# A change to a kernel

A Trainium2 kernel in Tile. Each change is traced through the code before it is run; then its result is given, and at the end why.

## The kernel

This version passes the check below. Parts that the changes do not touch are left out, as marked.

~~~python
import math
from contextlib import ExitStack
import concourse.bass as bass
import concourse.tile as tile
from concourse import mybir
from concourse.masks import make_identity
from concourse._compat import with_exitstack
F32 = mybir.dt.float32
BF16 = mybir.dt.bfloat16
I32 = mybir.dt.int32
AF = mybir.ActivationFunctionType
ALU = mybir.AluOpType
AX = mybir.AxisListType
PSUM = bass.MemoryType.PSUM
P = 128
B, S, D = 2, 256, 256
NT = 4
S2 = 4096
NKC = S2 // P
NEG = -1e20
@with_exitstack
def tile_perceiver(ctx: ExitStack, tc: tile.TileContext, t):
    nc = tc.nc
    def pool(es, name, bufs, space=None):
        kw = {} if space is None else {"space": space}
        return es.enter_context(tc.tile_pool(name=name, bufs=bufs, **kw))
    cst = pool(ctx, "cst", 1)
    until_xattn = ExitStack()
    big = pool(until_xattn, "big", 1)
    turn = [0]
    def evac(out, in_):
# ... lines 32 to 34 left out
        else:
            nc.scalar.copy(out, in_)
    def bcast(ap, n):
        return ap.unsqueeze(len(ap.shape)).to_broadcast(list(ap.shape) + [n])
    x = cst.tile([P, NT, D], F32, name="x")
    xn = cst.tile([P, NT, D], F32, name="xn")
    xnT = cst.tile([P, 2, NT * P], F32, name="xnT")
    nc.sync.dma_start(x, t["x"].rearrange("b (q p) d -> p (b q) d", p=P))
    V = big.tile([P, B * NKC, 16 * 17 + 16], F32, name="V")
    Vh = V[:, :, 0 : 16 * 17].rearrange("p n (h w) -> p n h w", w=17)
    nc.gpsimd.memset(V[:, :, 16 * 17 :], 0.0)
    for n in range(0, B * NKC, 32):
        nc.gpsimd.memset(Vh[:, n : n + 32, :, 16:17], 1.0)
    ident = cst.tile([P, P], F32, name="ident")
    make_identity(nc, ident)
    identb = cst.tile([P, P], BF16, name="identb")
    nc.vector.tensor_copy(identb, ident)
    eps = cst.tile([P, 1], F32, name="eps")
    nc.gpsimd.memset(eps, 1e-5)
    ones = cst.tile([P, P], F32, name="ones")
    nc.gpsimd.memset(ones, 1.0)
    upper = cst.tile([P, P], F32, name="upper")
    nc.gpsimd.affine_select(
        out=upper, in_=ones, compare_op=ALU.is_ge, fill=0.0, base=0,
        pattern=[[1, P]], channel_multiplier=-1,
    )
    falling = cst.tile([P, 16], F32, name="falling")
    nc.gpsimd.iota(falling, pattern=[[-1, 16]], base=16, channel_multiplier=0, allow_small_or_imprecise_dtypes=True)
    def layernorm_stats(mv, sm, tt):
        st = sm.tile([P, 6], F32, name="st", bufs=2)
        nc.vector.bn_stats(st, x[:, tt, :])
        nc.vector.bn_aggr(mv[:, tt, :], st)
    def layernorm_T(es, tag, scale_rows=None, mv=None):
        sm = pool(es, f"ln_{tag}", 1)
        pt = pool(es, f"lnp_{tag}", 2, PSUM)
        if mv is None:
            mv = sm.tile([P, NT, 2], F32, name="mv")
            for tt in range(NT):
                layernorm_stats(mv, sm, tt)
        rstd = sm.tile([P, NT], F32, name="rstd")
        nc.scalar.activation(rstd, mv[:, :, 1], AF.Sqrt, bias=eps)
        nc.vector.reciprocal(rstd, rstd)
        for tt in range(NT):
            nc.vector.tensor_scalar(
                xn[:, tt, :], x[:, tt, :], mv[:, tt, 0:1], rstd[:, tt : tt + 1],
                op0=ALU.subtract, op1=ALU.mult,
            )
            if scale_rows is not None:
                nc.vector.tensor_scalar_mul(xn[:, tt, :], xn[:, tt, :], scale_rows[:, tt % 2 : tt % 2 + 1])
        transpose_tokens(pt, xnT, xn)
    def transpose_tokens(pt, dst, src, name="ps_t"):
        for k in range(2):
            ps = pt.tile([P, NT * P], F32, name=name)
            for tt in range(NT):
                nc.tensor.transpose(
                    ps[:, tt * P : (tt + 1) * P], src[:, tt, k * P : (k + 1) * P], ident
                )
            evac(dst[:, k, :], ps)
# ... lines 93 to 99 stand in the diff
            nc.vector.reduce_max(top, v, axis=AX.X)
            nc.vector.tensor_tensor(s, v, bcast(top, n), ALU.is_equal)
            nc.vector.tensor_tensor(s, s, rank, ALU.mult)
            nc.vector.reduce_max(top, s, axis=AX.X)
# ... lines 104 to 116 stand in the diff
            nc.sync.dma_start(
                ct, t["ctxT"][e].rearrange("(k p) f -> p k f", p=P)[:, :, fb * FB : (fb + 1) * FB]
            )
            n0 = e * NKC + fb * (FB // P)
            cn = ctp.tile([P, FB // P, D], F32, name="cn")
            nc.sync.dma_start(
                cn,
                t["ctx"][e, fb * FB : (fb + 1) * FB, :].rearrange("(n p) d -> p n d", p=P),
            )
            for j in range(FB // P):
                nc.gpsimd.tensor_copy(Vh[:, n0 + j, :, 0:16], cn[:, j, :].rearrange("p (h w) -> p h w", w=16))
            return ct, cn
        cts = {(0, 0): load_ctx(0, 0)}
        with ExitStack() as es1:
            layernorm_T(es1, "a")
        pp = pool(es, "ph", 3, PSUM)
        pa = pool(es, "pacc", 2, PSUM)
# ... lines 134 to 137 left out
        for j, at, n in ((0, 0, "DQ"), (0, 64, "DQ"), (1, 0, "DKV"), (1, 64, "KR")):
            nc.gpsimd.dma_start(
                w1[:, j, :, at : at + 32], t[f"L0_attn_W_{n}"].rearrange("(k p) c -> p k c", p=P)
            )
            nc.gpsimd.dma_start(b1[at : at + 32, j : j + 1], t[f"L0_attn_b_{n}"].unsqueeze(1))
        nc.vector.memset(b1[32:33, :], 1.0)
        nc.vector.memset(b1[96:97, 0:1], 1.0)
        bDKV = wm.tile([P, 32], F32, name="bDKV")
        nc.gpsimd.dma_start(bDKV, t["L0_attn_b_DKV"].partition_broadcast(P))
        wO = wm.tile([P, 8, D], F32, name="wO")
        nc.gpsimd.dma_start(wO, t["L0_attn_W_O"].rearrange("(h p) c -> p h c", p=P))
        wup = wm.tile([33, 3, 1024], F32, name="wup")
        for j, n in enumerate(("UQ", "UK", "UV")):
            nc.gpsimd.dma_start(wup[0:32, j, :], t[f"L0_attn_W_{n}"])
            nc.gpsimd.dma_start(wup[32:33, j, :], t[f"L0_attn_b_{n}"].unsqueeze(0))
        wqr = wm.tile([33, 256], F32, name="wqr")
        nc.gpsimd.dma_start(wqr[0:32, :], t["L0_attn_W_QR"])
        nc.gpsimd.dma_start(wqr[32:33, :], t["L0_attn_b_QR"].unsqueeze(0))
        up = wm.tile([P, 3, 8, 64], F32, name="up")
        nc.vector.memset(up, 0.0)
        M = wm.tile([96, 8, 64], F32, name="M")
        nc.vector.memset(M, 0.0)
        N4 = wm.tile([P, 2, D], F32, name="N4")
        bO = wm.tile([P, D], F32, name="bO")
        nc.gpsimd.dma_start(bO, t["L0_attn_b_O"].partition_broadcast(P))
        def mla_weights(pp):
            for j in range(3):
                pw = pp.tile([P, 2, D], F32, name="ph")
                pv = pw.rearrange("p a b -> p (a b)").rearrange("p (h c) -> p h c", c=64)
                for h in range(8):
                    nc.tensor.transpose(pv[:, h, 0:33], wup[:, j, h * P : (h + 1) * P], ident[0:33, 0:33])
                evac(up[:, j, :, 0:33], pv[:, :, 0:33])
            pm = pp.tile([P, 2, D], F32, name="ph")
            pmv = pm.rearrange("p a b -> p (a b)").rearrange("p (h c) -> p h c", c=64)
            for h in range(8):
                nc.tensor.matmul(
                    pmv[0:33, h, :], lhsT=up[:, 1, h, 0:33], rhs=up[:, 0, h, :], start=True, stop=True
                )
            for h in range(8):
                nc.tensor.matmul(
                    pmv[64:96, h, 0:33], lhsT=wqr[:, h * 32 : (h + 1) * 32], rhs=ident[0:33, 0:33],
                    start=True, stop=True,
                )
            nc.vector.tensor_copy(M[0:33], pmv[0:33])
            nc.scalar.copy(M[64:96, :, 0:33], pmv[64:96, :, 0:33])
            pn = pp.tile([P, 2, D], F32, name="ph")
            for h in range(8):
                j = h % 4
                nc.tensor.matmul(
                    pn[32 * j : 32 * j + 32, h // 4, :], lhsT=up[:, 2, h, 0:32], rhs=wO[:, h, :],
                    start=True, stop=True,
                )
            nc.vector.tensor_copy(N4, pn)
            rows = ctp.tile([P, 2, FB], F32, name="ct")[:, 0, :].rearrange("p (h q) -> p h q", q=P)
            nc.scalar.copy(rows, bcast(up[:, 2, :, 32], P))
            pb = pp.tile([P, 2, D], F32, name="ph")
# ... lines 194 to 199 stand in the diff
            for j in range(2):
                for qb in range(2):
                    nc.tensor.matmul(
                        acc[e][qb],
                        lhsT=g[:, j, qb * P : (qb + 1) * P],
                        rhs=cn[:, fc % 8 + j, :],
                        start=(fc + j == 0),
                        stop=(fc + j == NKC - 1),
                    )
            if fc + 2 == NKC:
                for qb in range(2):
                    xs = x[:, e * 2 + qb, :]
                    nc.vector.tensor_add(xs, acc[e][qb], xs)
        waiting = None
        for e, fc in pairs:
            fb = fc // 8
            if fc % 8 == 0:
                nxt = (e, fb + 1) if fb + 1 < 4 else (e + 1, 0)
                if nxt[0] < B:
                    cts[nxt] = load_ctx(*nxt)
            if fc == 0:
                acc[e] = [pa.tile([P, D], F32, name=f"acc{qb}") for qb in range(2)]
            ct, cn = cts[(e, fb)]
            ph = pp.tile([P, 2, D], F32, name="ph")
            for j in range(2):
                for k in range(2):
                    f0 = (fc % 8 + j) * P
                    nc.tensor.matmul(
                        ph[:, j, :], lhsT=ct[:, k, f0 : f0 + P], rhs=xnT[:, k, e * D : (e + 1) * D],
                        start=(k == 0), stop=(k == 1),
                    )
            g = gp.tile([P, 2, D], F32, name="g")
            nc.scalar.activation(g, ph, AF.Gelu_apprx_tanh)
# ... lines 233 to 239 stand in the diff
            layernorm_T(es1, "b")
        wk = pool(es, "mla", 1)
        wk2 = pool(es, "mla2", 2)
        p_sc = pool(es, "mla_s", 4, PSUM)
        p_t = pool(es, "mla_t", 2, PSUM)
        p_u = pool(es, "mla_u", 1, PSUM)
        p_j = pool(es, "mla_j", 1, PSUM)
        scale = 1.0 / math.sqrt(128 + 32)
        cq = wk.tile([P, NT * P], F32, name="cq")
        ck_ = wk.tile([P, NT * P], F32, name="ck_")
        nc.gpsimd.memset(cq[96:128, :], 0.0)
        for j, (dst, m) in enumerate(((ck_, 96), (cq, 97))):
            jj = 1 - j
            pc = p_sc.tile([P, 512], F32, name="sc")
            for k in range(2):
                nc.tensor.matmul(
                    pc[0:m, :], lhsT=w1[:, jj, k, 0:m], rhs=xnT[:, k, :], start=(k == 0), stop=(k == 1)
                )
            nc.vector.tensor_scalar_add(dst[0:m, :], pc[0:m, :], b1[0:m, jj : jj + 1])
        ckv = wk.tile([P, NT, 32], F32, name="ckv")
        pk = p_j.tile([P, NT, 32], F32, name="pj")
        for tt in range(NT):
            for k in range(2):
                nc.tensor.matmul(
                    pk[:, tt, :], lhsT=xnT[:, k, tt * P : (tt + 1) * P], rhs=w1[:, 1, k, 0:32],
                    start=(k == 0), stop=(k == 1),
                )
        nc.vector.tensor_add(ckv, pk, bDKV.unsqueeze(1).to_broadcast([P, NT, 32]))
        G = wk.tile([P, 4, NT * P], F32, name="G")
        def keys_of(p):
            pg = p_sc.tile([P, 512], F32, name="sc")
            for j in range(2):
                nc.tensor.matmul(
                    pg[64 * j : 64 * j + 64, :], lhsT=M[:, 2 * p + j, :], rhs=ck_[0:96, :], start=True, stop=True
                )
            nc.scalar.copy(G[:, p, :], pg)
        def scores(b, p):
            scs = [p_sc.tile([P, 2, S], F32, name="sc") for _ in range(2)]
            for qb in range(2):
                for j in range(2):
                    q0 = b * S + qb * P
                    nc.tensor.matmul(
                        scs[j][:, qb, :], lhsT=cq[64 * j : 64 * j + 64, q0 : q0 + P],
                        rhs=G[64 * j : 64 * j + 64, p, b * S : (b + 1) * S], start=True, stop=True,
                    )
            prs = []
            for j in range(2):
                sc = scs[j]
                mx = wk2.tile([P, 2], F32, name="mx")
                nc.vector.reduce_max(mx, sc, axis=AX.X)
                nc.vector.tensor_scalar_mul(mx, mx, -scale)
                pr = wk2.tile([P, 2, S], F32, name="pr", bufs=4)
                den = wk2.tile([P, 2], F32, name="den")
                for qb in range(2):
                    nc.scalar.activation(
                        pr[:, qb, :], sc[:, qb, :], AF.Exp, bias=mx[:, qb : qb + 1], scale=scale,
                        accum_out=den[:, qb : qb + 1],
                    )
                nc.vector.reciprocal(den, den)
                nc.vector.tensor_tensor(pr, pr, bcast(den, S), ALU.mult)
# ... lines 300 to 302 left out
        uT = wk.tile([P, B, 2, S], F32, name="uT")
        def values(b, p, prs):
            grp = p // 2
            if p % 2 == 0:
                pus[b, grp] = p_u.tile([P, S], F32, name="pu")
            pu = pus[b, grp]
            prTs = []
            for j in range(2):
                pT = p_t.tile([P, 2, S], F32, name="pT")
                for kb in range(2):
                    for qb in range(2):
                        nc.tensor.transpose(
                            pT[:, kb, qb * P : (qb + 1) * P], prs[j][:, qb, kb * P : (kb + 1) * P], ident
                        )
                prT = wk2.tile([P, 2, S], F32, name="prT", bufs=4)
                nc.scalar.copy(prT, pT)
                prTs.append(prT)
            for kb in range(2):
                for j in range(2):
                    r = 32 * ((p % 2) * 2 + j)
                    nc.tensor.matmul(
                        pu[r : r + 32, :], lhsT=ckv[:, 2 * b + kb, :], rhs=prTs[j][:, kb, :],
                        start=(kb == 0), stop=(kb == 1),
                    )
            if p % 2:
                nc.vector.tensor_copy(uT[:, b, grp, :], pu)
        def project_out(b):
            for qb in range(2):
                tt = b * 2 + qb
                px = p_j.tile([P, D], F32, name="pj")
                for grp in range(2):
                    nc.tensor.matmul(
                        px, lhsT=uT[:, b, grp, qb * P : (qb + 1) * P], rhs=N4[:, grp, :],
                        start=(grp == 0), stop=(grp == 1),
                    )
                nc.vector.tensor_add(x[:, tt, :], px, x[:, tt, :])
        for tt in range(NT):
            nc.vector.tensor_add(x[:, tt, :], x[:, tt, :], bO)
        keys_of(0)
        held = None
        for b in range(B):
            for p in range(4):
                prs = scores(b, p)
                if b == 0 and p + 1 < 4:
                    keys_of(p + 1)
                if held:
                    values(*held)
                    if held[1] == 3:
                        project_out(held[0])
                held = (b, p, prs)
# ... lines 353 to 379 stand in the diff
            nc.sync.dma_start(wg, srcs[0].rearrange("(k p) f -> p k f", p=P))
            nc.sync.dma_start(wu, srcs[1].rearrange("(k p) f -> p k f", p=P))
# ... lines 382 to 398 stand in the diff
                    pl[:, tt, :], lhsT=xnT[:, k, tt * P : (tt + 1) * P], rhs=gw[:, k, :],
                    start=(k == 0), stop=(k == 1),
                )
        prob = sm.tile([P, NT, 8], F32, name="prob")
        red = sm.tile([P, NT], F32, name="red")
        nc.vector.reduce_max(red, pl, axis=AX.X)
        nc.vector.tensor_tensor(prob, pl, bcast(red, 8), ALU.subtract)
        nc.scalar.activation(prob, prob, AF.Exp)
# ... lines 407 to 503 stand in the diff
    bq = wh.tile([P, 3, 2], F32, name="bq")
    dft = wh.tile([P, 2, D], F32, name="dft")
    gates = wh.tile([P, 16], F32, name="gates")
    with ExitStack() as es:
        sm = pool(es, "xa", 2)
        wk = pool(es, "xa1", 1)
        UNITS = [(b, h) for b in range(B) for h in range(16)]
        KEYS = 5
        kbuf = []
        for i in range(KEYS):
            kt_ = wk.tile([P, 1024], F32, name=f"keys{i}")
            nc.gpsimd.memset(kt_, 1.0)
# ... lines 516 to 527 left out
        wo = wk.tile([P, 2, D], F32, name="wo")
        nc.sync.dma_start(wo, t["w_outT"].rearrange("(k p) c -> p k c", p=P))
        bo = wk.tile([P, D], F32, name="bo")
        nc.gpsimd.dma_start(bo, t["L1_xattn_b_out"].partition_broadcast(P))
        stack = wk.tile([P, 32], F32, name="stack")
        for g in range(4):
            nc.vector.tensor_copy(stack[32 * g : 32 * g + 32, :], ident[32 * g : 32 * g + 32, 32 * g : 32 * g + 32])
        q0 = wk.tile([P, 4, S], F32, name="q0")
        nc.gpsimd.memset(q0, 0.0)
        npad = []
        for i in range(2):
            n_ = wk.tile([P, 2, 4, 32], F32, name=f"npad{i}")
            nc.gpsimd.memset(n_, 0.0)
            npad.append(n_)
        with ExitStack() as es1:
            layernorm_T(es1, "d", scale_rows=anyq)
        def load_queries(u, queues):
# ... lines 545 to 548 left out
            for g in range(4):
                queues[g % len(queues)].dma_start(
                    q0[32 * g : 32 * g + 16, u % 4, :], xnT[p0 : p0 + 16, h // 8, b * S : (b + 1) * S]
# ... lines 552 to 554 left out
        for j, n in enumerate("qkv"):
            nc.sync.dma_start(wq[:, j], t[f"W{n}T"].rearrange("(k p) e -> p k e", p=P))
            with nc.allow_non_contiguous_dma(reason="biases by channel"):
# ... lines 558 to 560 left out
        p_s = pool(es, "xa_s", 2, PSUM)
        p_e = pool(es, "xa_e", 3, PSUM)
        p_a = pool(es, "xa_a", 1, PSUM)
        pa = p_a.tile([P, S], F32, name="pav")
        ao = wk.tile([P, NT, D], F32, name="ao")
        LEAD = 12
        mxs, q1s = {}, {}
        def max_mms(i):
            u, s = divmod(i, 8)
            b, h = UNITS[u]
            qb, c, gp = s // 4, (s // 2) % 2, s % 2
            if s == 0:
                load_keys(u + 2)
                load_queries(u + 2, (nc.sync,))
                mxs[u] = sm.tile([P, 2, 4], F32, name="mx", bufs=3)
            pm = p_s.tile([P, 2, 512], F32, name="pm")
            for j in range(2):
                g = 2 * gp + j
                nc.tensor.matmul(
                    pm[:, j, :], lhsT=q0[32 * g : 32 * g + 32, u % 4, qb * P : (qb + 1) * P],
# ... lines 581 to 583 left out
            view = maskN[:, qb, :].rearrange("p (g c k) -> p g c k", g=4, c=2)[:, 2 * gp : 2 * gp + 2, c, :]
# ... lines 585 to 592 left out
        def queries(u):
            b, h = UNITS[u]
            pt = p_e.tile([P, 512], F32, name="pe")[:, 0:S]
# ... lines 596 to 606 left out
        def combine(u, av):
            b, h = UNITS[u]
            pt = p_e.tile([P, 512], F32, name="pe")
# ... lines 610 to 619 left out
        held = []
# ... lines 621 to 623 left out
        for T in range(-LEAD, n_steps + 4):
            i = T + LEAD
            tiles = []
            if 0 <= T < n_steps:
# ... lines 628 to 630 left out
                for g in gs:
                    pe = p_e.tile([P, 512], F32, name="pe")
                    kt = g * 8 + 2 * tp
# ... lines 634 to 692 left out
        for n0 in (0, 8):
# ... lines 694 to 705 left out
        for tt in range(NT):
# ... lines 707 to 741 left out
    with ExitStack() as es:
        wk = pool(es, "ha", 1)
# ... lines 744 to 760 left out
        ps = pool(es, "ha_p", 6, PSUM)
        ps2 = pool(es, "ha_c", 2, PSUM)
# ... lines 763 to 823 left out
        def running_sum(b):
            pc = ps2.tile([P, 2, D], F32, name="pc")
# ... lines 826 to 829 left out
        def back(b, pc, qn):
# ... lines 831 to 835 left out
            pt = ps.tile([P, 2, S], F32, name="pf")
# ... lines 837 to 840 left out
            nc.scalar.copy(zT, pt)
            po = ps.tile([P, 2, D], F32, name="pf")
# ... lines 843 to 850 left out
            for tt in (2 * b, 2 * b + 1):
                layernorm_stats(mvf, wk, tt)
# ... lines 853 to 867 left out
        pg = ps.tile([P, 2, D], F32, name="pf")
        for k in range(2):
            nc.tensor.matmul(pg[:, 0, 0:16], lhsT=ones, rhs=sims[:, k, :], start=(k == 0), stop=(k == 1))
        rs = wl.tile([P, 16], F32, name="rs")
        nc.scalar.activation(rs, pg[:, 0, 0:16], AF.Sqrt)
# ... lines 873 to 875 left out
        nc.vector.tensor_mul(sims, sim, rs.unsqueeze(1).to_broadcast([P, 2, 16]))
    with ExitStack() as es:
        with ExitStack() as es1:
            layernorm_T(es1, "f", mv=mvf)
        wk = pool(es, "me", 1)
        wk2 = pool(es, "me2", 2)
        pb = pool(es, "me_p", 2, PSUM)
        pa = pool(es, "me_a", 4, PSUM)
        E = 16
        sq = wk2.tile([P, D], F32, name="sq2")
        rn = wk.tile([P, NT], F32, name="rn")
        for tt in range(NT):
            nc.scalar.activation(sq, xn[:, tt, :], AF.Square, accum_out=rn[:, tt : tt + 1])
        nc.scalar.activation(rn, rn, AF.Sqrt)
        early = wk.tile([P, 1], F32, name="early")
# ... lines 891 to 893 left out
        select = wk.tile([E, E, 64], F32, name="select")
        nc.gpsimd.tensor_copy(select, bcast(ident[0:E, 0:E], 64))
        selectf = select.rearrange("e f d -> e (f d)")
        causal = wk.tile([P, 2, S], F32, name="causal")
        nc.gpsimd.memset(causal, 0.0)
        nc.gpsimd.affine_select(
            out=causal, in_=causal, compare_op=ALU.is_ge, fill=-1e30, base=0,
            pattern=[[P, 2], [-1, S]], channel_multiplier=1,
        )
        pg = pa.tile([P, 2, S], F32, name="pa")
        for tt in range(NT):
            for k in range(2):
                nc.tensor.matmul(
                    pg[:, 0, tt * E : (tt + 1) * E], lhsT=xnT[:, k, tt * P : (tt + 1) * P], rhs=sims[:, k, :],
                    start=(k == 0), stop=(k == 1),
                )
        lg = wk.tile([P, NT, E], F32, name="lg")
        nc.vector.tensor_tensor(
            lg, pg[:, 0, 0 : NT * E].rearrange("p (t e) -> p t e", e=E), bcast(rn, E), ALU.mult
        )
        nc.vector.tensor_tensor(lg, lg, sig.unsqueeze(1).to_broadcast([P, NT, E]), ALU.subtract)
        rw = wk.tile([P, NT, E], F32, name="rw")
        nc.vector.tensor_scalar_max(rw, lg, 0.0)
        red = wk.tile([P, NT], F32, name="red2")
# ... lines 918 to 924 stand in the diff
        nc.vector.reduce_max(none, mask, axis=AX.X)
        nc.vector.tensor_scalar(none, none, -1.0, 1.0, op0=ALU.mult, op1=ALU.add)
        nc.vector.tensor_mul(sel, sel, bcast(none, E))
        nc.vector.tensor_add(mask, mask, sel)
        nc.vector.tensor_mul(rw, rw, mask)
        nc.vector.reduce_sum(red, rw, axis=AX.X)
        nc.vector.reciprocal(red, red)
        nc.vector.tensor_mul(rw, rw, bcast(red, E))
        qkv = wk.tile([P, NT, 4, 64], F32, name="qkv")
        def project(tt, j):
            pp = pb.tile([P, 1024], F32, name="pp")
            for hf in range(2):
                for k in range(2):
                    nc.tensor.matmul(
                        pp[:, hf * 512 : (hf + 1) * 512], lhsT=xnT[:, k, tt * P : (tt + 1) * P],
                        rhs=proj[:, j, k, hf * 512 : (hf + 1) * 512], start=(k == 0), stop=(k == 1),
                    )
            pw = wk2.tile([P, 1024], F32, name="pw", bufs=3)
            nc.vector.tensor_tensor(
                pw.rearrange("p (e d) -> p e d", d=64), pp.rearrange("p (e d) -> p e d", d=64),
                bcast(rw[:, tt, :], 64), ALU.mult,
            )
            if (tt, j) == (NT - 1, 2):
                nc.vector.reduce_sum(qkv[:, tt, j, :], pw.rearrange("p (e d) -> p d e", d=64), axis=AX.X)
                nc.scalar.copy(qkv[:, tt, 3, :], qkv[:, tt, 2, :])
                return
            for n in (512, 256, 128):
                nc.gpsimd.tensor_tensor(pw[:, 0:n], pw[:, 0:n], pw[:, n : 2 * n], ALU.add)
            for d in (j, 3) if j == 2 else (j,):
                nc.gpsimd.tensor_tensor(qkv[:, tt, d, :], pw[:, 0:64], pw[:, 64:128], ALU.add)
        def attention(b):
            tts = (2 * b, 2 * b + 1)
            pt = pa.tile([P, 2, S], F32, name="pa")
            for j in range(2):
                for n, tt in enumerate(tts):
                    nc.tensor.transpose(pt[0:64, j, n * P : (n + 1) * P], qkv[:, tt, j, :], ident)
            qkT = wk2.tile([64, 2, S], F32, name="qkT")
            nc.scalar.copy(qkT, pt[0:64])
# ... lines 963 to 970 left out
            for n in range(2):
                nc.vector.tensor_tensor_reduce(
                    out=sc[:, n, :], in0=psc[:, n, :], in1=causal[:, n, :], scale=1.0, scalar=-3.0e38,
                    op0=ALU.add, op1=ALU.max, accum_out=mx[:, n : n + 1],
# ... lines 975 to 984 left out
            nc.vector.tensor_tensor(pr, pr, bcast(den, S), ALU.mult)
            pt = pa.tile([P, 2, S], F32, name="pa")
            for n, tt in enumerate(tts):
                nc.tensor.transpose(pt[0:E, 0, n * P : (n + 1) * P], rw[:, tt, :], ident)
            rwT = wk2.tile([E, S], F32, name="rwT")
            nc.scalar.copy(rwT, pt[0:E, 0, :])
            R = wk2.tile([P, 8, S], F32, name="R")
            for h in range(2):
                pR = pb.tile([P, 1024], F32, name="pp")
# ... lines 994 to 999 left out
                nc.scalar.copy(R[:, 4 * h : 4 * h + 4, :].rearrange("p n q -> p (n q)"), pR)
            yield
            pt = pa.tile([P, 2, S], F32, name="pa")
# ... lines 1003 to 1013 left out
            at = wk2.tile([P, S], F32, name="at")
# ... lines 1015 to 1029 left out
        for tt in range(2):
# ... lines 1031 to 1033 left out
        for tt in range(2, NT):
# ... lines 1035 to 1039 left out
        for _ in attention(1):
# ... lines 1041 to 1083 left out
~~~

## The check

Each version is built for the chip and then run in the instruction-level simulator with its race detector on. The run must end, and the outputs must be finite and agree with the reference within bounds. A version can fail by a data race, a semaphore race, a deadlock, NaN or inf, wrong values, a read of memory that it has not written, or a refusal by the build. The simulator fills memory that was never written with NaN and refuses most reads of bytes that still belong to an earlier tile. Tile gives a tile its slot at its first write; tiles of one tag take their slots in the order in which the code first writes them, while other ready work may be reordered; a deadlock over slots is found when the kernel is built.

## Change 1, to the kernel above

~~~diff
--- before.py
+++ after.py
@@ -93,7 +93,8 @@
     def chosen_two(sm, vals, n, tag, far):
         rank = falling[:, 0:n].unsqueeze(1).to_broadcast([P, NT, n])
         top = sm.tile([P, NT], F32, name=f"top{tag}")
-        sel = [sm.tile([P, NT, n], F32, name=f"sel{tag}{i}") for i in range(2)]
+        both = sm.tile([P, 2, NT, n], F32, name=f"sel{tag}")
+        sel = [both[:, i] for i in range(2)]
         rest = sm.tile([P, NT, n], F32, name=f"rest{tag}")
         for i, v in enumerate((vals, rest)):
             s = sel[i]
@@ -104,13 +105,24 @@
             nc.vector.tensor_tensor(s, s, bcast(top, n), ALU.is_equal)
             if i == 0:
                 nc.vector.scalar_tensor_tensor(rest, s, -far, vals, op0=ALU.mult, op1=ALU.add)
-        nc.vector.tensor_add(sel[0], sel[0], sel[1])
-        return sel[0]
+        return both
+    maskN = big.tile([P, 2, S2], BF16, name="maskN")
+    maskA = big.tile([P, 4, S], BF16, name="maskA")
+    maskM = big.tile([P, 28, S], I32, name="maskM")
+    anyq = big.tile([P, 2], F32, name="anyq")
+    anyb = big.tile([P, S], BF16, name="anyb")
+    def step_tiles(s):
+        return (2 - 2 * (s % 2), 3 - 2 * (s % 2)), s // 2
+    added_tiles = sorted(step_tiles(s)[0][1] * 8 + 2 * step_tiles(s)[1] for s in (1, 5))
+    by_vector = [step_tiles(s)[0][0] * 8 + 2 * step_tiles(s)[1] for s in (0, 3, 6)]
+    ADDED = {kt: 2 * n for n, kt in enumerate(added_tiles)}
+    KEPT = {kt: 2 * n for n, kt in enumerate(k for k in range(0, NKC, 2) if k not in ADDED)}
     mla = ExitStack()
     wm = pool(mla, "mla_w", 1)
     with ExitStack() as es:
         ctp = pool(es, "ctp", 2)
         gp = pool(es, "gp", 3)
+        mp = pool(es, "mask_i", 1)
         FB = 1024
         def load_ctx(e, fb):
             ct = ctp.tile([P, 2, FB], F32, name="ct")
@@ -194,6 +206,41 @@
             for h in range(8):
                 nc.tensor.matmul(pb[:, 0, :], lhsT=rows[:, h, :], rhs=wO[:, h, :], start=(h == 0), stop=(h == 7))
             nc.vector.tensor_add(bO, pb[:, 0, :], bO)
+        anyp = mp.tile([P, 2, 8], F32, name="anyp")
+        def mask_part(i, pp):
+            if i < 16:
+                qb, c = i // 8, i % 8
+                mi = mp.tile([P, 512], I32, name="mi")
+                nc.sync.dma_start(mi, t["mask"][0, 0, qb * P : (qb + 1) * P, c * 512 : (c + 1) * 512])
+                dst = maskN[:, qb, c * 512 : (c + 1) * 512]
+                nc.vector.tensor_scalar(dst, mi, 0.0, NEG, op0=ALU.is_equal, op1=ALU.mult)
+                nc.vector.reduce_max(anyp[:, qb, c : c + 1], dst, axis=AX.X)
+            elif i == 16:
+                nc.vector.reduce_max(anyq, anyp, axis=AX.X)
+                nc.vector.tensor_scalar(anyq, anyq, NEG / 2, None, op0=ALU.is_gt)
+                rows = mp.tile([P, 2, P], F32, name="anyrows")
+                nc.vector.tensor_copy(rows, bcast(anyq, P))
+                pq = pp.tile([P, 2, D], F32, name="ph")
+                for qb in range(2):
+                    nc.tensor.matmul(
+                        pq[:, 0, qb * P : (qb + 1) * P], lhsT=rows[:, qb, :], rhs=ident, start=True, stop=True
+                    )
+                    nc.vector.tensor_scalar_mul(maskN[:, qb, :], maskN[:, qb, :], anyq[:, qb : qb + 1])
+                nc.vector.tensor_copy(anyb, pq[:, 0, :])
+            else:
+                kt = 2 * (i - 17)
+                mi = mp.tile([P, 512], I32, name="mi")
+                v = mi.rearrange("p (n q) -> p n q", q=S)
+                nc.sync.dma_start(v, t["maskT"][kt * P : (kt + 2) * P, :].rearrange("(n p) q -> p n q", p=P))
+                rows = anyb.unsqueeze(1).to_broadcast([P, 2, S])
+                if kt in ADDED:
+                    dst = maskA[:, ADDED[kt] : ADDED[kt] + 2, :]
+                    nc.vector.scalar_tensor_tensor(dst, v, 0.0, rows, op0=ALU.is_equal, op1=ALU.mult)
+                    nc.vector.tensor_scalar(dst, dst, NEG, None, op0=ALU.mult)
+                else:
+                    dst = maskM[:, KEPT[kt] : KEPT[kt] + 2, :]
+                    nc.vector.scalar_tensor_tensor(dst, v, 0.0, rows, op0=ALU.is_equal, op1=ALU.mult)
+                    nc.vector.tensor_scalar(dst, dst, -1.0, 1.0, op0=ALU.mult, op1=ALU.add)
         pairs = [(e, fc) for e in range(B) for fc in range(0, NKC, 2)]
         acc = {}
         def second(e, fc, g, cn):
@@ -233,7 +280,9 @@
             if waiting:
                 second(*waiting)
             waiting = (e, fc, g, cn)
+            mask_part(e * 16 + fc // 2, pp)
         second(*waiting)
+        mask_part(32, pp)
         mla_weights(pp)
     with ExitStack() as es:
         with ExitStack() as es1:
@@ -353,27 +402,22 @@
         values(*held)
         project_out(1)
     mla.close()
-    maskN = big.tile([P, 2, S2], BF16, name="maskN")
-    maskA = big.tile([P, 4, S], BF16, name="maskA")
-    maskM = big.tile([P, 28, S], I32, name="maskM")
-    anyq = big.tile([P, 2], F32, name="anyq")
-    anyb = big.tile([P, S], BF16, name="anyb")
-    def step_tiles(s):
-        return (2 - 2 * (s % 2), 3 - 2 * (s % 2)), s // 2
-    added_tiles = sorted(step_tiles(s)[0][1] * 8 + 2 * step_tiles(s)[1] for s in (1, 5))
-    by_vector = [step_tiles(s)[0][0] * 8 + 2 * step_tiles(s)[1] for s in (0, 3, 6)]
-    ADDED = {kt: 2 * n for n, kt in enumerate(added_tiles)}
-    KEPT = {kt: 2 * n for n, kt in enumerate(k for k in range(0, NKC, 2) if k not in ADDED)}
     with ExitStack() as es:
         wp = pool(es, "moe_w", 2)
+        dr = pool(es, "moe_d", 1, bass.MemoryType.DRAM)
         DF = 688
         NC6 = 6
         size = [P] * 5 + [DF - 5 * P]
+        TILES, ALWAYS = 15, 9
+        xnd = dr.tile([NT * P, D], F32, name="xnd")
+        eod = dr.tile([TILES * P, D], F32, name="eod")
         def load_expert(e):
-            if e < 8:
-                srcs = [t[f"L0_ffn_we_{n}"][e] for n in ("gate", "up", "down")]
+            if e is None:
+                srcs = [t[f"L0_ffn_sw_{n}"] for n in ("gate", "up", "down")]
             else:
-                srcs = [t[f"L0_ffn_sw_{n}"] for n in ("gate", "up", "down")]
+                srcs = [
+                    t[f"L0_ffn_we_{n}"][bass.ds(e, 1)].rearrange("e a b -> (e a) b") for n in ("gate", "up", "down")
+                ]
             wg = wp.tile([P, 2, DF], F32, name="wg")
             wu = wp.tile([P, 2, DF], F32, name="wu")
             wd = wp.tile([P, NC6, D], F32, name="wd")
@@ -382,17 +426,83 @@
             nc.sync.dma_start(wd[:, 0:5, :], srcs[2][0 : 5 * P, :].rearrange("(c p) h -> p c h", p=P))
             nc.sync.dma_start(wd[0 : size[5], 5, :], srcs[2][5 * P : DF, :])
             return wg, wu, wd
-        experts = [8, 0, 1, 2, 3, 4, 5, 6, 7]
-        loaded = {e: load_expert(e) for e in experts[:2]}
+        shared = load_expert(None)
         with ExitStack() as es1:
             layernorm_T(es1, "c")
+        nc.sync.dma_start(xnd.rearrange("(n p) d -> p n d", p=P), xn)
         sm = pool(es, "moe_s", 1)
         hp = pool(es, "moe_h", 2)
-        ps = pool(es, "moe_p", 2, PSUM)
+        ps = pool(es, "moe_p", 1, PSUM)
+        ps2 = pool(es, "moe_q", 2, PSUM)
+        steps = sm.tile([P, 4], F32, name="steps")
+        nc.gpsimd.iota(steps, pattern=[[P, 4]], base=0, channel_multiplier=0, allow_small_or_imprecise_dtypes=True)
+        place = sm.tile([P, P], F32, name="place")
+        nc.gpsimd.iota(place, pattern=[[1, P]], base=1, channel_multiplier=0, allow_small_or_imprecise_dtypes=True)
+        tiles = sm.tile([P, TILES], F32, name="tiles")
+        nc.gpsimd.iota(tiles, pattern=[[1, TILES]], base=0, channel_multiplier=0, allow_small_or_imprecise_dtypes=True)
+        token = sm.tile([P, NT], F32, name="token")
+        nc.gpsimd.iota(token, pattern=[[P, NT]], base=0, channel_multiplier=1, allow_small_or_imprecise_dtypes=True)
+        upto = sm.tile([P, 8, 8], F32, name="upto")
+        nc.gpsimd.affine_select(
+            out=upto, in_=ones[:, 0:64].rearrange("p (a b) -> p a b", b=8), compare_op=ALU.is_ge, fill=0.0,
+            base=0, pattern=[[1, 8], [-1, 8]], channel_multiplier=0,
+        )
         gw = sm.tile([P, 2, 8], F32, name="gw")
         with nc.allow_non_contiguous_dma(reason="small"):
             nc.gpsimd.dma_start(gw, t["gate_wT"].rearrange("(k p) e -> p k e", p=P))
-        pl = ps.tile([P, NT, 8], F32, name="pl", bufs=1)
+        def token_tile(tt):
+            return [xnT[:, k, tt * P : (tt + 1) * P] for k in range(2)]
+        def up(xT, w):
+            wg, wu, _ = w
+            ga = ps.tile([P, 512], F32, name="ga")
+            gb = ps.tile([P, 512], F32, name="gb")
+            ua = ps.tile([P, 512], F32, name="ua")
+            for out, m, f0, n in ((ga, wg, 0, 512), (gb[:, 0:176], wg, 512, 176), (gb[:, 256:432], wu, 512, 176), (ua, wu, 0, 512)):
+                for k in range(2):
+                    nc.tensor.matmul(out[:, 0:n], lhsT=xT[k], rhs=m[:, k, f0 : f0 + n], start=(k == 0), stop=(k == 1))
+            h = hp.tile([P, DF], F32, name="h")
+            nc.scalar.activation(h[:, 0:512], ga, AF.Silu)
+            nc.scalar.activation(h[:, 512:DF], gb[:, 0:176], AF.Silu)
+            nc.vector.tensor_mul(h[:, 512:DF], gb[:, 256:432], h[:, 512:DF])
+            nc.vector.tensor_mul(h[:, 0:512], ua, h[:, 0:512])
+            return h
+        def turned(h):
+            pT = ps.tile([P, 8, P], F32, name="pT")
+            for c in range(NC6):
+                m = size[c]
+                nc.tensor.transpose(pT[0:m, c, :], h[:, c * P : c * P + m], ident)
+            hT = hp.tile([P, NC6, P], F32, name="hT")
+            nc.scalar.copy(hT[:, 0:4, :], pT[:, 0:4, :])
+            nc.vector.tensor_copy(hT[:, 4, :], pT[:, 4, :])
+            nc.vector.tensor_copy(hT[0 : size[5], 5, :], pT[0 : size[5], 5, :])
+            return hT
+        def down(hT, w):
+            py = ps.tile([P, D], F32, name="py")
+            for c in range(NC6):
+                m = size[c]
+                nc.tensor.matmul(py, lhsT=hT[0:m, c, :], rhs=w[2][0:m, c, :], start=(c == 0), stop=(c == NC6 - 1))
+            return py
+        def gathered(j):
+            xg = hp.tile([P, D], F32, name="xg")
+            nc.gpsimd.indirect_dma_start(
+                out=xg, out_offset=None, in_=xnd,
+                in_offset=bass.IndirectOffsetOnAxis(ap=slot_token[:, j : j + 1], axis=0),
+            )
+            return xg
+        def slot_tile(xg):
+            px = ps2.tile([P, D], F32, name="px")
+            for k in range(2):
+                nc.tensor.transpose(px[:, k * P : (k + 1) * P], xg[:, k * P : (k + 1) * P], ident)
+            xT = hp.tile([P, 2, P], F32, name="xT")
+            nc.vector.tensor_copy(xT, px.rearrange("p (k q) -> p k q", k=2))
+            return [xT[:, k, :] for k in range(2)]
+        def keep(j, py):
+            eo = hp.tile([P, D], F32, name="eo")
+            nc.scalar.copy(eo, py)
+            nc.sync.dma_start(eod[j * P : (j + 1) * P, :], eo)
+        def add_shared(tt, py):
+            nc.vector.tensor_add(x[:, tt, :], py, x[:, tt, :])
+        pl = ps2.tile([P, D], F32, name="px")[:, 0 : NT * 8].rearrange("p (n e) -> p n e", e=8)
         for tt in range(NT):
             for k in range(2):
                 nc.tensor.matmul(
@@ -407,97 +517,150 @@
         nc.vector.reduce_sum(red, prob, axis=AX.X)
         nc.vector.reciprocal(red, red)
         nc.vector.tensor_mul(prob, prob, bcast(red, 8))
-        cw = chosen_two(sm, prob, 8, "moe", 4.0)
-        nc.vector.tensor_mul(cw, cw, prob)
-        nc.vector.reduce_sum(red, cw, axis=AX.X)
+        two = chosen_two(sm, prob, 8, "moe", 4.0)
+        chosen = sm.tile([P, NT, 8], F32, name="chosen")
+        nc.vector.tensor_add(chosen, two[:, 0], two[:, 1])
+        h = up(token_tile(0), shared)
+        pc = ps2.tile([P, D], F32, name="px")[:, 0:64].rearrange("p (a n e) -> p a n e", a=2, e=8)
+        flat = chosen.rearrange("p n e -> p (n e)")
+        nc.tensor.matmul(pc[:, 0].rearrange("p n e -> p (n e)"), lhsT=ones, rhs=flat, start=True, stop=True)
+        nc.tensor.matmul(pc[:, 1].rearrange("p n e -> p (n e)"), lhsT=upper, rhs=flat, start=True, stop=True)
+        before = sm.tile([P, NT + 1, 8], F32, name="before")
+        nc.vector.memset(before[:, 0, :], 0.0)
+        for tt in range(NT):
+            nc.vector.tensor_add(before[:, tt + 1, :], pc[:, 0, tt, :], before[:, tt, :])
+        more = sm.tile([P, 8, 4], F32, name="more")
+        nc.vector.tensor_tensor(
+            more, bcast(before[:, NT, :], 4), steps.unsqueeze(1).to_broadcast([P, 8, 4]), ALU.is_gt
+        )
+        count = sm.tile([P, 8], F32, name="count")
+        nc.vector.reduce_sum(count, more, axis=AX.X)
+        sums = sm.tile([P, 8, 8], F32, name="sums")
+        nc.vector.tensor_tensor(sums, upto, count.unsqueeze(1).to_broadcast([P, 8, 8]), ALU.mult)
+        end = sm.tile([P, 8], F32, name="end")
+        nc.vector.reduce_sum(end, sums, axis=AX.X)
+        past = sm.tile([1, TILES, 8], F32, name="past")
+        nc.vector.tensor_tensor(
+            past, end[0:1].unsqueeze(1).to_broadcast([1, TILES, 8]), bcast(tiles[0:1, :], 8), ALU.is_le
+        )
+        which = sm.tile([1, TILES + 1], F32, name="which")
+        nc.vector.reduce_sum(which[:, 0:TILES], past, axis=AX.X)
+        nc.vector.tensor_scalar_min(which[:, 0:TILES], which[:, 0:TILES], 7.0)
+        nc.vector.tensor_copy(which[:, TILES : TILES + 1], end[0:1, 7:8])
+        whichi = sm.tile([1, TILES + 1], I32, name="whichi")
+        nc.vector.tensor_copy(whichi, which)
+        rank = sm.tile([P, NT, 8], F32, name="rank")
+        nc.vector.tensor_add(rank, pc[:, 1], before[:, 0:NT, :])
+        part = sm.tile([P, 2, NT, 8], F32, name="part")
+        nc.vector.tensor_tensor(part, two, rank.unsqueeze(1).to_broadcast([P, 2, NT, 8]), ALU.mult)
+        rk = sm.tile([P, 2, NT], F32, name="rk")
+        nc.vector.reduce_sum(rk, part, axis=AX.X)
+        nc.vector.tensor_sub(end, end, count)
+        nc.vector.tensor_tensor(
+            part, two, end.unsqueeze(1).unsqueeze(1).to_broadcast([P, 2, NT, 8]), ALU.mult
+        )
+        tl = sm.tile([P, 2, NT], F32, name="tl")
+        nc.vector.reduce_sum(tl, part, axis=AX.X)
+        over = sm.tile([P, 2, NT, 3], F32, name="over")
+        nc.vector.tensor_tensor(
+            over, bcast(rk, 3), steps[:, 1:4].unsqueeze(1).unsqueeze(1).to_broadcast([P, 2, NT, 3]), ALU.is_gt
+        )
+        dv = sm.tile([P, 2, NT], F32, name="dv")
+        nc.vector.reduce_sum(dv, over, axis=AX.X)
+        nc.vector.tensor_add(tl, tl, dv)
+        nc.vector.scalar_tensor_tensor(rk, dv, -float(P), rk, op0=ALU.mult, op1=ALU.add)
+        inplace = sm.tile([P, 2, NT, P], F32, name="inplace")
+        intile = sm.tile([P, 2, NT, TILES], F32, name="intile")
+        nc.vector.tensor_tensor(
+            intile, bcast(tl, TILES), tiles.unsqueeze(1).unsqueeze(1).to_broadcast([P, 2, NT, TILES]), ALU.is_equal
+        )
+        nc.vector.tensor_tensor(
+            intile, intile, bcast(token.unsqueeze(1).to_broadcast([P, 2, NT]), TILES), ALU.mult
+        )
+        nc.vector.tensor_tensor(
+            inplace, bcast(rk, P), place.unsqueeze(1).unsqueeze(1).to_broadcast([P, 2, NT, P]), ALU.is_equal
+        )
+        pt = ps2.tile([P, D], F32, name="px")[:, 0:TILES]
+        for i in range(2):
+            for tt in range(NT):
+                nc.tensor.matmul(
+                    pt, lhsT=inplace[:, i, tt, :], rhs=intile[:, i, tt, :],
+                    start=(i + tt == 0), stop=(i + tt == NT),
+                )
+        slot_token = sm.tile([P, TILES], I32, name="slot_token")
+        nc.vector.tensor_copy(slot_token, pt)
+        nc.vector.scalar_tensor_tensor(tl, tl, float(P), rk, op0=ALU.mult, op1=ALU.add)
+        slot = sm.tile([P, 2, NT], I32, name="slot")
+        nc.vector.tensor_scalar_add(slot, tl, -1.0)
+        nc.vector.tensor_tensor(part, two, prob.unsqueeze(1).to_broadcast([P, 2, NT, 8]), ALU.mult)
+        cw = sm.tile([P, 2, NT], F32, name="cw")
+        nc.vector.reduce_sum(cw, part, axis=AX.X)
+        nc.vector.tensor_add(red, cw[:, 0], cw[:, 1])
         nc.vector.tensor_scalar_add(red, red, 1e-20)
         nc.vector.reciprocal(red, red)
-        nc.vector.tensor_mul(cw, cw, bcast(red, 8))
-        mp = pool(es, "mask_i", 1)
-        m_in = t["mask"][0, 0]
-        mT_in = t["maskT"]
-        def mask_part(i):
-            if i < 4:
-                qb, hf = i // 2, i % 2
-                mi = mp.tile([P, 2048], I32, name="mi")
-                nc.gpsimd.dma_start(mi, m_in[qb * P : (qb + 1) * P, hf * 2048 : (hf + 1) * 2048])
-                dst = maskN[:, qb, hf * 2048 : (hf + 1) * 2048]
-                nc.vector.tensor_scalar(dst, mi, 0.0, NEG, op0=ALU.is_equal, op1=ALU.mult)
-            elif i == 4:
-                nc.vector.reduce_max(anyq, maskN, axis=AX.X)
-                nc.vector.tensor_scalar(anyq, anyq, NEG / 2, None, op0=ALU.is_gt)
-                rows = sm.tile([P, 2, P], F32, name="anyrows")
-                nc.vector.tensor_copy(rows, bcast(anyq, P))
-                pq = ps.tile([P, S], F32, name="pl", bufs=1)
-                for qb in range(2):
-                    nc.tensor.matmul(
-                        pq[:, qb * P : (qb + 1) * P], lhsT=rows[:, qb, :], rhs=ident, start=True, stop=True
-                    )
-                    nc.vector.tensor_scalar_mul(maskN[:, qb, :], maskN[:, qb, :], anyq[:, qb : qb + 1])
-                nc.vector.tensor_copy(anyb, pq)
+        nc.vector.tensor_mul(cw, cw, red.unsqueeze(1).to_broadcast([P, 2, NT]))
+        def expert_of(j):
+            return nc.values_load(
+                whichi[0:1, j : j + 1], engines=[mybir.EngineType.SP], min_val=0, max_val=7,
+                skip_runtime_bounds_check_because="a sum of eight comparisons, at most seven by the minimum",
+            )
+        work = [("s", 0), ("s", 1)] + [("e", j) for j in range(ALWAYS)] + [("s", 2), ("s", 3)]
+        weights = {("s", 0): shared, ("s", 1): shared}
+        rows = {j: gathered(j) for j in range(2)}
+        weights["e", 0] = load_expert(expert_of(0))
+        xTs = {("s", tt): token_tile(tt) for tt in range(NT)}
+        def results(u, py):
+            if u[0] == "s":
+                add_shared(u[1], py)
             else:
-                n0 = (i - 5) * 8
-                mi = mp.tile([P, 2048], I32, name="mi")
-                nc.gpsimd.dma_start(
-                    mi.rearrange("p (n q) -> p n q", q=S),
-                    mT_in[n0 * P : (n0 + 8) * P, :].rearrange("(n p) q -> p n q", p=P),
-                )
-                view = mi.rearrange("p (n q) -> p n q", q=S)
-                rows = anyb.unsqueeze(1).to_broadcast([P, 2, S])
-                for k2 in range(0, 8, 2):
-                    v, kt = view[:, k2 : k2 + 2, :], n0 + k2
-                    if kt in ADDED:
-                        dst = maskA[:, ADDED[kt] : ADDED[kt] + 2, :]
-                        nc.vector.scalar_tensor_tensor(dst, v, 0.0, rows, op0=ALU.is_equal, op1=ALU.mult)
-                        nc.vector.tensor_scalar(dst, dst, NEG, None, op0=ALU.mult)
-                    else:
-                        dst = maskM[:, KEPT[kt] : KEPT[kt] + 2, :]
-                        nc.vector.scalar_tensor_tensor(dst, v, 0.0, rows, op0=ALU.is_equal, op1=ALU.mult)
-                        nc.vector.tensor_scalar(dst, dst, -1.0, 1.0, op0=ALU.mult, op1=ALU.add)
-        def up(e):
-            wg, wu, wd = loaded[e]
-            hT = hp.tile([P, NC6, NT * P], F32, name="hT")
-            for c in range(NC6):
-                m = size[c]
-                pg = ps.tile([P, 512], F32, name="pg")
-                pu = ps.tile([P, 512], F32, name="pu")
-                for w, pd in ((wg, pg), (wu, pu)):
-                    for k in range(2):
-                        nc.tensor.matmul(
-                            pd[0:m, :], lhsT=w[:, k, c * P : c * P + m], rhs=xnT[:, k, :],
-                            start=(k == 0), stop=(k == 1),
+                keep(u[1], py)
+        def rest(j):
+            with tc.If(n_tiles > j):
+                w = load_expert(expert_of(j))
+                xT = slot_tile(gathered(j))
+                hT = turned(up(xT, w))
+                keep(j, down(hT, w))
+                if j + 1 < TILES:
+                    rest(j + 1)
+        G = {}
+        for n, u in enumerate(work):
+            nxt = work[n + 1] if n + 1 < len(work) else None
+            hT = turned(h)
+            if n + 2 < len(work) and work[n + 2][0] == "e":
+                xTs[work[n + 2]] = slot_tile(rows[work[n + 2][1]])
+            if nxt:
+                h = up(xTs[nxt], weights[nxt])
+            py = down(hT, weights[u])
+            results(u, py)
+            if u == ("s", 1):
+                weights["e", 1] = load_expert(expert_of(1))
+            elif u[0] == "e":
+                j = u[1]
+                if j + 2 < ALWAYS:
+                    weights["e", j + 2] = load_expert(expert_of(j + 2))
+                elif j + 2 == ALWAYS:
+                    weights["s", 2] = weights["s", 3] = load_expert(None)
+            if n + 3 < len(work) and work[n + 3][0] == "e" and work[n + 3][1] >= 2:
+                rows[work[n + 3][1]] = gathered(work[n + 3][1])
+            if u == ("e", 4):
+                n_tiles = nc.values_load(
+                    whichi[0:1, TILES : TILES + 1], min_val=8, max_val=TILES,
+                    skip_runtime_bounds_check_because="the experts' tiles, of 1024 pairs",
+                )
+            if u == ("e", ALWAYS - 1):
+                rest(ALWAYS)
+                for tt in range(NT):
+                    for i in range(2):
+                        G[tt, i] = hp.tile([P, D], F32, name="G", bufs=8)
+                        nc.gpsimd.indirect_dma_start(
+                            out=G[tt, i], out_offset=None, in_=eod,
+                            in_offset=bass.IndirectOffsetOnAxis(ap=slot[:, i, tt : tt + 1], axis=0),
                         )
-                sg = hp.tile([P, 512], F32, name="sg")
-                nc.scalar.activation(sg[0:m, :], pg[0:m, :], AF.Silu)
-                nc.vector.tensor_mul(hT[0:m, c, :], pu[0:m, :], sg[0:m, :])
-            return hT
-        def down(e, hT):
-            wd = loaded[e][2]
-            for tt in range(NT):
-                py = ps.tile([P, D], F32, name="py")
-                for c in range(NC6):
-                    m = size[c]
-                    nc.tensor.matmul(
-                        py, lhsT=hT[0:m, c, tt * P : (tt + 1) * P], rhs=wd[0:m, c, :],
-                        start=(c == 0), stop=(c == NC6 - 1),
-                    )
-                xs = x[:, tt, :]
-                if e == 8:
-                    nc.vector.tensor_add(xs, py, xs)
-                else:
-                    nc.vector.scalar_tensor_tensor(
-                        xs, py, cw[:, tt, e : e + 1], xs, op0=ALU.mult, op1=ALU.add
-                    )
-        held = None
-        for i, e in enumerate(experts):
-            hT = up(e)
-            if held is not None:
-                down(*held)
-                if i + 1 < len(experts):
-                    loaded[experts[i + 1]] = load_expert(experts[i + 1])
-            mask_part(i)
-            held = (e, hT)
-        down(*held)
+        for tt in range(NT):
+            for i in range(2):
+                nc.vector.scalar_tensor_tensor(
+                    x[:, tt, :], G[tt, i], cw[:, i, tt : tt + 1], x[:, tt, :], op0=ALU.mult, op1=ALU.add
+                )
     last = ExitStack()
     wh = last.enter_context(tc.tile_pool(name="ha_w", bufs=1, side="right"))
     wq = wh.tile([P, 3, 2, D], F32, name="wq")
@@ -918,7 +1081,9 @@
         nc.vector.reduce_max(red, rw, axis=AX.X)
         nc.vector.tensor_tensor(rw, rw, bcast(red, E), ALU.subtract)
         nc.scalar.activation(rw, rw, AF.Exp)
-        sel = chosen_two(wk, lg, E, "me", 1e4)
+        two = chosen_two(wk, lg, E, "me", 1e4)
+        sel = two[:, 0]
+        nc.vector.tensor_add(sel, two[:, 0], two[:, 1])
         mask = wk.tile([P, NT, E], F32, name="mask")
         nc.vector.tensor_scalar(mask, lg, 0.0, None, op0=ALU.is_gt)
         none = wk.tile([P, NT], F32, name="none")
~~~

### Trace

1. The hunks, in order.
- `chosen_two`: one tile `both` [P,2,NT,n]; it returns both picks unsummed.
- The mask tiles of pool `big` are now made before the first phase; new pool `mask_i` in the first phase.
- `mask_part` is rewritten for 33 parts with `mi` [P,512] I32, `anyp`, `anyrows`, PSUM tag `ph`; it is called per pair and once after.
- The mixture phase: DRAM tiles `xnd` [512,256] and `eod` [1920,256], `load_expert` with `bass.ds`, PSUM pools `moe_p` (1 buf) and `moe_q` (2 bufs), routing tables, indirect gathers, nested `tc.If`.
- The last layer sums `two[:, 0]` and `two[:, 1]` itself.

2. `chosen_two`. `sel[i] = both[:, i]` is [P,NT,n], the shape used before. Both halves are written in the loop before `return both`. In the last hunk `tensor_add(sel, two[:, 0], two[:, 1])` overlaps its input exactly and rebuilds the old sum.

3. `mask_part` indices. `e * 16 + fc // 2` runs 0..31 and the last call is 32. i=0: qb 0, c 0; i=15: qb 1, c 7, so all of `anyp` [P,2,8] and `maskN` are written before i=16 reduces them. i=17 gives kt 0, i=32 gives kt 30, rows 3840..4096 of `maskT`. `added_tiles`: s=1 gives 1*8+0=8, s=5 gives 8+4=12, both even; the 14 other kt fill `KEPT` 0..26 of 28. `anyb` is written at i=16, before its first read at i=17. The DMAs are I32 to I32 on the sync queue, with no cast. `pq` takes a `ph` slot and is released by the copy into `anyb`; it has single-matmul groups only.

4. SBUF in the first phase, in bytes per partition. `cst`: 3*4096+512+256+32+512+512+64 = 14176. `big`: V 64*288*4 = 73728, masks 16384+2048+28672+32+512 = 47648. `mla_w`: wO 8192, wup 12288, wqr 1024, up 6144, M 2048, N4 2048, bO 1024, bDKV 128, w1 about 2048, about 35000. `ctp` 2*(8192+8192) = 32768, `gp` 6144, `mask_i` 2048+64+1024 = 3136. The sum is near 212600. The Trainium skill, "SBUF — State Buffer", gives about 208 KiB usable. The margin is a few hundred bytes, and the shapes of `w1` and `b1` are in lines left out, so the sum cannot be closed. In the attention phase, `ctp`, `gp` and `mask_i` (42048) give way to `cq`, `ck_` 4096, ckv 512, G 8192, uT 4096, pr 8192, prT 8192, about 33400, which is smaller.

5. SBUF in the mixture phase. `cst`+`big` 121376+14176 = 135552. `moe_w` 2*(5504+5504+6144) = 34304. `moe_h`: h 5504, hT 6144, xg 2048, xT 2048, eo 2048, G 8192 = 25984. `moe_s`: inplace 4096, place 512, intile 480, the rest about 3500. The total is about 204500, under the limit by 8 KiB.

6. PSUM banks. `ga`, `gb`, `ua` 1 each, `pT` 4096 bytes is 2, `py` 1, `px` twice is 2: 8 of 8. `lnp_c` has closed before these open. In `gb` the group on columns 0:176 ends at k=1 before the group on 256:432 starts. The Trainium skill, "PSUM — Partial Sum Buffer", says a first matmul clears bits and leaves data, so the first result stays readable. The same holds for `pc[:, 0]` and `pc[:, 1]`. Each transpose into `pT[0:m, c, :]` is 512 bytes inside one bank. `stop=(i + tt == NT)` holds only at i=1, tt=3, the last matmul; `start` only at 0,0.

7. Routing numbers. 512 tokens give 1024 pairs. `count` is ceil(total/128), by `is_gt` against 0,128,256,384. The tile count lies between 8 and 15, since the sum of ceilings is at most (1024+8*127)/128 = 15.9. `upper` keeps f−p ≥ 0, so `rank` is inclusive and 1-based. Rank 128: `over` is 0, place 128, slot tile*128+127. Rank 129: `dv` 1, place 1, next tile. An empty slot gets token 0, a valid row of `xnd`, which the sync DMA writes whole before the gathers. `which` is clipped to 7. `tensor_sub(end, end, count)` follows the reads of `end` for `past` and `which`. These indices agree.

8. Weight slots, 2 per tag. shared, then e0; after `down` of s1, e1 takes shared's slot; after `down` of e_j, e_{j+2} takes e_j's slot. After e7 (j+2 = 9) the shared reload takes e7's slot. At u = e8 the slots hold e8, whose last read is `down(hT, weights[u])` just issued, and the shared reload, still needed by s2's `down` and all of s3. So `rest` has one free slot. In `rest(9)`, `w` is last read by `down` before `rest(10)` loads, so one slot serves in turn.

9. Other tags at `rest(ALWAYS)`. `h` for s2 is live across the block in one of 2 slots; the inner `up` takes the other and `turned` frees it. `xg`, `xT`, `eo`, `hT` and the PSUM tags have no outer tile read after the block. `gathered` at n writes rows for work[n+3]: n=1 makes row 2 after `slot_tile(rows[0])` at n=0, n=7 makes row 8, read at n=8. Two slots suffice. Whether a tile whose last use lies in the body of an outer `tc.If` is released before the nested `tc.If` allocates is not shown in the printed lines; with one free slot for `wg`, `wu`, `wd` and `h`, a late release would stall the build.

10. The gather from `eod`. Tiles 0..8 are always written by `keep`; tile j ≥ 9 only when `n_tiles > j`. With `n_tiles` = 12, rows 1536..1919 stay unwritten. Does `slot` reach them? The largest `tl` is `end[7] - 1`, so the largest slot is below `n_tiles*128`; `whichi[0, TILES]` is that same `end[0:1, 7:8]`, copied before the subtraction. The indexed rows are written. The source operand names the whole of `eod`, yet only indexed rows are moved. The gathers stand after the block that writes `eod`, and `G` has 8 slots for 8 tiles.

11. Operands. Each VectorE instruction has at most one PSUM tensor input (`gb`, `ua`, `pc`, `py`). GpSimd touches only SBUF and DRAM. `hT[0:48, 5, :]` is written and read on 48 partitions; `pT[:, 0:4]` and `pT[:, 4]` come from full 128-wide transposes. The register for `bass.ds` is loaded on SP, which issues those DMAs. `past` has both inputs on partition 0.

12. Weighing. No printed line gives a certain fault. The possible ones, in order of meeting: SBUF overflow in the first phase, with a margin of a few hundred bytes; a slot stall in the nested `tc.If` with a single free slot; a complaint on the partly unwritten `eod`. The riskiest new access is the gather from `eod`, closed by `tensor_copy(which[:, TILES : TILES + 1], end[0:1, 7:8])` with `tc.If(n_tiles > j)`. The forecast is a pass, with modest confidence.

Verdict before the run: it passes the check (chance of passing: 57 in 100).

### Result

The version deadlocked.

~~~text
DeadlockException: Deadlock detected!
Tile wg_2109 (needed by I-2105, BassTileConditionalBlock from kernel.py::618) is waiting for a slot of tag 'wg' (without tag= or offset=, a tile's tag is its name) of pool 'moe_w' (bufs=2); only 1 of that tag's slots is held (by wg_2061), but this control-flow block can't start until as many are free as its body uses.
If the tiles on a line above must be live at the same time, raise bufs= for their tag or give some of them another tag.
  line 1245, in kernel: with tile.TileContext(nc) as tc:
~~~

## Trying a fix

The conditional block I-2105 needs slots for `wg_2109`. `moe_w` has two `wg` slots, one held by `wg_2061`, likely the shared reload issued after e7, which s2 and s3 still read. The outer block must find free as many slots as its whole body uses. Change 1 nests `rest(j + 1)` inside the `tc.If`, so that body holds six expert loads, j = 9 to 14, and evidently claims more than the one free slot. Step 8's serial reuse therefore does not let it start. The last shared readers are issued after the block and need tiles (`pT`, `ga`) of tags that the block writes first, so they cannot go ahead of it and free the slot. `wu`, `wd` and `h` have the same pattern; s2's `h` is live. The repair must limit each body to one tile per such tag: six consecutive conditionals keep order and placement, without 17152 more bytes for a third weight set.

~~~diff
--- before.py
+++ after.py
@@ -621,6 +621,4 @@
                 hT = turned(up(xT, w))
                 keep(j, down(hT, w))
-                if j + 1 < TILES:
-                    rest(j + 1)
         G = {}
         for n, u in enumerate(work):
@@ -649,5 +647,6 @@
                 )
             if u == ("e", ALWAYS - 1):
-                rest(ALWAYS)
+                for j in range(ALWAYS, TILES):
+                    rest(j)
                 for tt in range(NT):
                     for i in range(2):
~~~

Each of the six blocks now loads one `wg`, `wu` and `wd` and makes one `h`, which fits beside the shared weights and s2's `h`. The next block follows the previous block's releases. The same tiles run, since `n_tiles > j` is monotone in j. No space is added. Remaining risks are a later slot stall, the narrow SBUF total of the first phase and the partly written `eod`; a pass is likelier than not. Chance of passing: 73 in 100.

The patched version passed the check.

The pass confirms that six separate blocks cure the deadlock beside the live shared weights. One word may be too strong: the repair perhaps need not "limit each body to one tile per such tag", since issuing the shared reload and s2's `up` after the block would also leave both slots free (it helps only if the nest asks for two slots and not for six). Given up is the nesting, in which one false condition skipped all later comparisons. `h` was not tested alone.

## Why change 1 failed

The rule comes from the message, and that nested blocks count is inferred from the patch that passed: as the message puts it, this control-flow block can't start until as many slots of tag `wg` are free as its body, nested blocks included, uses. In this kernel the tile held for readers behind that block could not be waited out. Before the change the printed mixture phase had no `tc.If`: its expert loop was straight code, where each load waited only for the release of its own slot.

On a chip. The build stops while the instructions are being ordered, so no program exists and nothing reaches a chip.

The trace in hindsight. Step 8 counted the slots correctly ("So `rest` has one free slot") and then closed wrongly: "so one slot serves in turn". It assumed that a `tc.If` needs only one free slot at a time, as straight code does. The print showed the danger: `rest(j + 1)` sits inside the `with`, while `weights["s", 3]` is read after the block. Step 9 made the same assumption for `h`. It did foresee a build stall, but blamed "a late release" inside the nest, whereas the message names a demand at the block's entry. Step 12 ranked this as merely possible and forecast a pass with the question open. Its sentence "No printed line gives a certain fault" was false: the early `load_expert(None)` and the nested `rest` are both printed.

The other two worries of step 12 did not come true: the patched version built without an SBUF overflow, and the check accepted it with the gather from `eod` unchanged.

To carry over. When a change adds a `tc.If` whose body, nested blocks included, allocates tiles of a tag, list the tiles of that tag written before the block and read after it but not in it, and see that the slots they leave are as many as the body uses, at most `bufs`. One such tile in a two-slot tag was enough to stop the block from starting.
